# A change to a kernel

A Trainium2 kernel in raw Bass. Each change is traced through the code before it is run; then its result is given, and at the end why.

## The inputs

From the reference program:

~~~python
kernel_name = 'mk_seq_postln_d1_jaxref_r8_c759ae'
_drawn_inputs = setup_inputs
def setup_inputs(seed: int=0):
    np.random.seed(seed)
    _w = jnp.asarray
    def _L0_attn_setup():
        import jax, jax.numpy as jnp
        import numpy as np
        D_MODEL = 128
        N_HEADS = 16
        WINDOW = 32
        SEQ = 512
        BATCH = 1
        NEG_INF = -1e+30
        key = jax.random.key(seed)
        ks = jax.random.split(key, 5)
        scale = 0.02
        inp = {'x': jax.random.normal(ks[0], (BATCH, SEQ, D_MODEL), jnp.float32)}
        for i, name in enumerate(['Wq', 'Wk', 'Wv', 'Wo']):
            inp[name] = jax.random.normal(ks[1 + i], (D_MODEL, D_MODEL), jnp.float32) * scale
        for name in ['bq', 'bk', 'bv', 'bo']:
            inp[name] = jnp.zeros((D_MODEL,), jnp.float32)
        return inp
    _L0_attn_in = _L0_attn_setup()
    def _L0_ffn_setup():
        import jax, jax.numpy as jnp
        import numpy as np
        B, S, D, E, F, TOP_K = (4, 256, 128, 8, 512, 2)
        key = jax.random.key(seed)
        k0, k1, k2, k3 = jax.random.split(key, 4)
        init = lambda k, shape, fan: (jax.random.normal(k, shape, jnp.float32) / np.sqrt(fan)).astype(jnp.float32)
        return {'x': jax.random.normal(k0, (B, S, D), jnp.float32), 'gate_w': init(k1, (D, E), D), 'w1': init(k2, (E, D, F), D), 'b1': jnp.zeros((E, F), jnp.float32), 'w2': init(k3, (E, F, D), F), 'b2': jnp.zeros((E, D), jnp.float32)}
    _L0_ffn_in = _L0_ffn_setup()
    _d = {'L0_attn_x': _L0_attn_in['x'], 'L0_attn_Wq': _L0_attn_in['Wq'], 'L0_attn_bq': _L0_attn_in['bq'], 'L0_attn_Wk': _L0_attn_in['Wk'], 'L0_attn_bk': _L0_attn_in['bk'], 'L0_attn_Wv': _L0_attn_in['Wv'], 'L0_attn_bv': _L0_attn_in['bv'], 'L0_attn_Wo': _L0_attn_in['Wo'], 'L0_attn_bo': _L0_attn_in['bo'], 'L0_ffn_gate_w': _L0_ffn_in['gate_w'], 'L0_ffn_w1': _L0_ffn_in['w1'], 'L0_ffn_b1': _L0_ffn_in['b1'], 'L0_ffn_w2': _L0_ffn_in['w2'], 'L0_ffn_b2': _L0_ffn_in['b2']}
    _x0 = _d['L0_attn_x']
    _d['L0_attn_x'] = jax.random.normal(jax.random.fold_in(jax.random.key(seed), 1), (32, 256, 128), dtype=_x0.dtype)
    del _x0
    return _d
def setup_inputs(seed=0):
    import zlib
    import numpy as np
    out = dict(_drawn_inputs(seed))
    spreads = {'L0_attn_bq': (0.0, 0.8),
     'L0_attn_bk': (0.0, 0.8),
     'L0_attn_bv': (0.0, 0.1),
     'L0_attn_bo': (0.0, 0.1),
     'L0_ffn_b1': (0.0, 0.1),
     'L0_ffn_b2': (0.0, 0.1)}
    factors = {'L0_attn_Wq': 7.801, 'L0_attn_Wk': 7.443}
    for name, (base, spread) in spreads.items():
        noise = np.random.default_rng([zlib.crc32(name.encode()), seed]).standard_normal(out[name].shape)
        drawn = base * np.exp(spread * noise) if base else spread * noise
        out[name] = jnp.asarray(drawn.astype(out[name].dtype))
    for name, factor in factors.items():
        out[name] = (out[name] * factor).astype(out[name].dtype)
    return out
~~~

## The kernel

This version passes the check below. Parts that the changes do not touch are left out, as marked.

~~~python
import numpy as np
import concourse.bass as bass
from concourse import mybir
from contextlib import ExitStack
U32, I32 = mybir.dt.uint32, mybir.dt.int32
FP32, FP16, BF16 = mybir.dt.float32, mybir.dt.float16, mybir.dt.bfloat16
ALU = mybir.AluOpType
ACT = mybir.ActivationFunctionType
AX = mybir.AxisListType
P = 128
B, S, D = 32, 256, 128
H, HD, WINDOW = 16, 8, 32
TILES = B * S // P
TPB = S // P
NJ = P // WINDOW
KEYS = 2 * WINDOW
HALF = H // 2
UP = 64.0
SCORE_SCALE = float(HD) ** -0.5 / (UP * UP)
FAR = 65504.0
EPS = 1e-5
QT = 4
QUADS = TILES // QT
QS = QT * P
GH, GL = 8, 2
MR = 2 * WINDOW
KC = MR + 3 * GL * HD
VW = HD + 1
VC = 2 * 4 * VW
# ... lines 30 to 36 stand in the diff
BATCHES = list(zip(BATCH_START, BATCH_SIZES))
BIG = 1e30
ZEROED = 4
NE, F, TOPK = 8, 512, 2
TOKENS = B * S
NT = 256
NH = NT // P
FC = F // P
REGION = TOKENS + NT
SLOTS = TOKENS * TOPK // NT + NE - 1
ROW = 132
YW = D + NE
C_ID, C_E1 = 128, 129
NOWHERE = float((1 << 20) // TOKENS)
WUP = 256.0
BUP = 128.0
CH = 4
W_B1, W_B2, W_ALL = 4 * F, 4 * F + 2 * FC, 4 * F + 2 * FC + D
WBUFS, XBUFS, DBUFS, ZROWS, HBUFS = 5, 4, 6, 3, 3
# ... lines 56 to 60 left out
def view(ap, dims, offset=0):
    return bass.AP(tensor=ap.tensor, offset=ap.offset + offset, ap=[ap.ap[0]] + dims)
# ... lines 63 to 82 left out
def build(nc, x, xT_in_dram, wq, wk, wv, wo, bq, bk, bv, bo, gate_w, w1, b1, w2, b2, c_ident, c_kmask, c_qhot, c_tri, c_tab, out):
# ... lines 84 to 86 left out
    with ctx:
        def sb(name, shape, dt=FP32):
            return ctx.enter_context(nc.sbuf_tensor(name, shape, dt))
        def sem(name):
            return ctx.enter_context(nc.semaphore(name))
# ... lines 92 to 114 left out
        xT = sb("xT", [P, 3, QS])
        q_nat = sb("q_nat", [P, 2, 2, QS], FP16)
        k_nat = sb("k_nat", [P, 2, 2, QS], FP16)
        Q4 = sb("Q4", [P, 2, GH, QS], FP16)
        v_nat = sb("v_nat", [P, 2, QT, 2 * VC])
        VB = sb("VB", [P, 2, 2, QT * NJ, VC])
        KM_WORDS = 2 * H * (WINDOW + QS) // 2
        area = sb("area", [P, KM_WORDS])
        KM_flat = area[:, :].bitcast(FP16).rearrange("p (b h c) -> p b h c", b=2, h=H)
        KM = area[:, :].bitcast(FP16).rearrange("p (b g l c) -> p b l g c", b=2, g=GH, l=GL)
        taken = [0]
        def late(words, pattern, dt=FP32, **sizes):
            a = area[:, taken[0]:taken[0] + words]
            taken[0] += words
            return (a if dt == FP32 else a.bitcast(dt)).rearrange(pattern, **sizes)
        E = sb("E", [P, 2, H * KEYS])
        PT = sb("PT", [P, 2, 2, NJ, P])
        nmax = sb("nmax", [P, 2, H], BF16)
# ... lines 133 to 143 left out
        same = sb("same", [P, 8, NE])
        mark = sb("mark", [P, 8, NE])
        rest = sb("rest", [P, 8, NE])
        hot = [sb(n, [P, TOPK, 8, NE]) for n in ("hot_even", "hot_odd")]
# ... lines 148 to 153 left out
        padrow = sb("padrow", [P, NH, ROW])
        wall32 = sb("wall", [P, NE * W_ALL // 2])
        wall = wall32[:, :].bitcast(FP16).rearrange("p (e c) -> p e c", e=NE)
        wall_words = wall32[:, :].rearrange("p (e c) -> p e c", e=NE)
        b1_all = wall_words[:, :, W_B1 // 2:W_B2 // 2]
        w_up32 = sb("w_up32", [P, 2, F])
        b2h = wall[:, :, W_B2:W_ALL]
        b2raw = sb("b2raw", [64, NE, D])
# ... lines 162 to 180 left out
        xh, xl = (sb(n, [P, HBUFS, NT], FP16) for n in ("xh", "xl"))
        G = VB[:, :, :, :, :].rearrange("p q b n c -> p (q b n c)")[:, 0:2 * FC * NT].rearrange("p (b c t) -> p b c t", b=2, c=FC)
        Hh, Hl = (late(HBUFS * FC * NT // 2, "p (b c t) -> p b c t", FP16, b=HBUFS, c=FC) for n in range(2))
# ... lines 184 to 192 left out
        zin = late(ZBUFS * TOPK * CH * D, "p (b k n d) -> p b k n d", b=ZBUFS, k=TOPK, n=CH)
        yout = late(YBUFS * CH * D, "p (b n d) -> p b n d", b=YBUFS, n=CH)
        st2 = late(MBUFS * CH * 6, "p (b n d) -> p b n d", b=MBUFS, n=CH)
        mv2 = late(MBUFS * CH * 2, "p (b n d) -> p b n d", b=MBUFS, n=CH)
        rstd2 = late(MBUFS * CH, "p (b n) -> p b n", b=MBUFS)
        var2 = late(MBUFS * CH, "p (b n) -> p b n", b=MBUFS)
        nmr2 = late(MBUFS * CH, "p (b n) -> p b n", b=MBUFS)
        pS = ctx.enter_context(nc.psum_tensor("pS", [P, 2, 512], FP32))
        pT = ctx.enter_context(nc.psum_tensor("pT", [P, 2, 512], FP32))
        pO = ctx.enter_context(nc.psum_tensor("pO", [P, 2, 512], FP32))
        pC = ctx.enter_context(nc.psum_tensor("pC", [P, 512], FP32))
        pM = ctx.enter_context(nc.psum_tensor("pM", [P, 512], FP32))
        m_out = pM[:, 0:YW]
        m_rank = [pM[:, n:n + 8 * NE] for n in (256, 256 + 8 * NE)]
        vwin = nc.dram_tensor("vwin", (2, WINDOW + QS, 2 * VC), FP32, kind="Internal").ap()
        xs = nc.dram_tensor("xs", (NE * REGION + NT, ROW), FP32, kind="Internal").ap()
# ... lines 209 to 218 stand in the diff
        b2_zero = sem("b2_zero")
        proj_scaled = sem("proj_scaled")
        tables_cast = sem("tables_cast")
        setup_mm = sem("setup_mm")
        setup_rd = sem("setup_rd")
        bias_done = sem("bias_done")
        y_zero = sem("y_zero")
        bias_step = sem("bias_step")
        bias_split = sem("bias_split")
        k_full = sem("k_full")
        q_full = sem("q_full")
        v_full = sem("v_full")
        k_hi = sem("k_hi")
        q_hi = sem("q_hi")
        v_done = sem("v_done")
        k_split = sem("k_split")
# ... lines 235 to 264 left out
        w_in = [sem(f"w_in_{n}") for n in range(NE // 2)]
        b1_in = sem("b1_in")
# ... lines 267 to 269 left out
        b2_in = sem("b2_in")
        b2_done = sem("b2_done")
        pads_out = sem("pads_out")
        tail_out = sem("tail_out")
# ... lines 274 to 289 left out
        hl_done = sem("hl_done")
        z_full = sem("z_full")
        z_done = sem("z_done")
        dstf_done = sem("dstf_done")
        dst_done = sem("dst_done")
        zs_out = [sem(f"zs_out_{n}") for n in range(ZROWS)]
        z_in = [sem(f"z_in_{n}") for n in range(ZBUFS)]
        z0a_done = sem("z0a_done")
        z0b_done = sem("z0b_done")
        z1_done = sem("z1_done")
        sum_full = sem("sum_full")
        st2_done = sem("st2_done")
        mv2_done = sem("mv2_done")
        var2_done = sem("var2_done")
        rstd2_done = sem("rstd2_done")
        nmr2_done = sem("nmr2_done")
        yout_done = sem("yout_done")
# ... lines 307 to 312 stand in the diff
            return not isinstance(c, int) or 0 <= c < CHUNKS
        def by_twos(eng, step, total):
            for i in range(FILL):
                for u in range(2):
                    step(i, u)
            with eng.Fori(FILL, total // 2) as i:
                for u in range(2):
                    step(i, u)
            for u in range(2):
                step(total // 2, u)
            step(total // 2 + 1, 0)
        def expert_steps(step):
            for s in range(SLOTS + LAG_O + 1):
                step(s)
        def total(c):
            return (pS, pT)[c % 4 // 2][:, c % 2, :]
        @block.sync
        def _(sp):
            def load_x(g):
                if 0 <= g < QUADS:
                    reach(sp, proj_full, QT * (g - 2))
                    sp.dma_start(xT[:, g % 3, :], xT_in_dram[:, g * QS:(g + 1) * QS]).then_inc(xT_in[g % 3], 16)
                    sp.dma_start(Y[:, g * QT:(g + 1) * QT, 0:D], xt_dram[:, g * QT:(g + 1) * QT, :]).then_inc(y_in[g % 3], 16)
            for w, d in ((Wk, wk), (Wq, wq)):
                sp.dma_start(w[:, :], d).then_inc(proj_in, 16)
            for w, d in ((kb, bk), (qb, bq)):
                sp.dma_start(w[:, :], d.rearrange("(a b) -> a b", b=1)).then_inc(proj_in, 16)
            load_x(0)
            sp.dma_start(ident[:, :], c_ident).then_inc(consts_in, 16)
            sp.dma_start(stage[:, :], c_tri).then_inc(consts_in, 16)
            sp.dma_start(Wvg[:, 0:D], wv).then_inc(consts_in, 16)
            sp.dma_start(Wox[:, 0:D], wo).then_inc(consts_in, 16)
            sp.dma_start(Wg[:, :], gate_w).then_inc(consts_in, 16)
            sp.dma_start(tab[:, :], c_tab).then_inc(consts_in, 16)
            for w, d in ((vb_col, bv), (bo_col, bo)):
                sp.dma_start(w[:, :], d.rearrange("(a b) -> a b", b=1)).then_inc(consts_in, 16)
            sp.dma_start(bo_row[:, :], bo.rearrange("(a b) -> a b", a=1)).then_inc(consts_in, 16)
# ... lines 350 to 355 stand in the diff
                            r = MR + part * GL * HD + l * HD
                            sp.dma_start(KM[r:r + HD, g % 2, l, :, WINDOW:],
                                         k_nat[l * GH * HD:(l + 1) * GH * HD, g % 2, have, :]).then_inc(km_in[g % 2], 16)
            def spread_q(g):
                if 0 <= g < QUADS:
                    reach(sp, q_split, g + 1)
                    reach(sp, scores_full, 2 * QT * (g - 1))
                    for part, have in enumerate((0, 1, 0)):
                        r = MR + part * GL * HD
                        sp.dma_start(Q4[r:r + GL * HD, g % 2, :, :], q_nat[:, g % 2, have, :]).then_inc(q4_in[g % 2], 16)
            def spread_v(g, h):
                if 0 <= g < QUADS:
                    p, r = g % 2, WINDOW + h * QS // 2
                    reach(sp, v_done, 2 * g + h + 1)
                    for n in range(2):
                        reach(sp, vb_in[p][n], 32 * (g // 2))
                    sp.dma_start(vwin[p, r:r + QS // 2, :].rearrange("(n t) c -> t n c", n=QT // 2),
                                 v_nat[:, p, h * QT // 2:(h + 1) * QT // 2, :]).then_inc(vwin_out[p][h], 16)
            def gather_v(g, h):
                if 0 <= g < QUADS:
                    p, m, r = g % 2, h * QT * NJ // 2, h * QS // 2
                    reach(sp, vwin_out[p][h], 16 * (g // 2 + 1))
                    reach(sp, pv_full, 2 * QT * (g - 1))
                    for b in range(2):
                        sp.dma_start(VB[64 * b:64 * b + 64, p, b, m:m + QT * NJ // 2, :],
                                     view(vwin[p, r:r + 2 * WINDOW, b * VC:(b + 1) * VC], [[WINDOW * 2 * VC, QT * NJ // 2], [1, VC]])).then_inc(vb_in[p][h], 16)
# ... lines 382 to 388 stand in the diff
            sp.wait_ge(vpad_out, 32)
            sp.wait_ge(vb_zero, 1)
# ... lines 391 to 403 stand in the diff
                spread_q(g + 1)
# ... lines 405 to 414 stand in the diff
                sp.dma_start(xs[bass.ds(row, NT), :].rearrange("(n p) c -> p n c", p=P), padrow[:, :, :]).then_inc(pads_out, 16)
            sp.wait_ge(table_done, 1)
            sp.wait_ge(b1_in, 16)
            sp.wait_ge(w_lo, 2 * NE)
            sp.wait_ge(b2_done, 2)
            def load_rows(s):
                if in_steps(s):
                    row = sp.value_load(start_i[0:1, s:s + 1], min_val=0, max_val=NE * REGION)
                    reach(sp, dstf_done, s - XBUFS + 1)
                    sp.dma_start(xg[:, s % XBUFS, :, :], xs[bass.ds(row, NT), :].rearrange("(n p) c -> p n c", p=P)).then_inc(xg_in[s % XBUFS], 16)
            def load_weights(s):
                if in_steps(s):
                    e = sp.value_load(expert_i[0:1, s:s + 1], min_val=0, max_val=NE - 1)
                    reach(sp, z_full, s - WBUFS + 1)
                    sp.dma_start(wbuf32[:, s % WBUFS, :], wall_words[:, bass.ds(e, 1), :].rearrange("p a c -> p (a c)")).then_inc(wb_in[s % WBUFS], 16)
            load_weights(0)
            load_weights(1)
# ... lines 432 to 434 left out
            sp.wait_ge(tail_out, 16)
# ... lines 436 to 450 left out
                    sp.dma_start(out_t[:, c * CH:(c + 1) * CH, :], yout[:, c % YBUFS, :, :]).then_inc(yout_out[c % YBUFS], 16)
            for c in range(ZBUFS):
                load_chunk(c)
            for c in range(CHUNKS):
                load_chunk(c + ZBUFS)
                store_chunk(c)
            for n in range(YBUFS):
                sp.wait_ge(yout_out[n], 16 * ((CHUNKS + YBUFS - 1 - n) // YBUFS))
        @block.gpsimd
        def _(pool):
            pool.memset(ones_row[:, :], 1.0).then_inc(zeroed, 1)
            pool.memset(neg_half[:, :], -0.5).then_inc(zeroed, 1)
            pool.memset(eps[:, :], EPS).then_inc(zeroed, 1)
            pool.memset(padrow[:, :, :], 0.0).then_inc(pad_zero, 1)
            pool.wait_ge(pad_zero, 1)
            pool.memset(padrow[:, :, C_ID:C_ID + 1], NOWHERE).then_inc(zeroed, 1)
            pool.memset(v_nat[:, :, :, :], 1.0).then_inc(v_ones, 1)
# ... lines 468 to 473 stand in the diff
                nc.gpsimd.tensor_tensor(var_eps[:, k % 2, 0:size], mv[:, t0:t0 + size, 1], view(eps[:, :], [[0, size]]), ALU.add).then_inc(var_done, 1)
                reach(pool, var_done, k + 1)
                nc.gpsimd.tensor_tensor(rstd[:, t0:t0 + size], var_eps[:, k % 2, 0:size], view(neg_half[:, :], [[0, size]]), ALU.pow).then_inc(rstd_done, 1)
            def dispatch(t, k, s):
                reach(pool, pos_done, k + 1)
                reach(pool, y_done, t + 1)
                for c in range(TOPK):
                    if live(s):
                        reach(pool, scores_full, 2 * s + c + 1)
                    nc.gpsimd.indirect_dma_start(xs, bass.IndirectOffsetOnAxis(ap=pos[:, c, t:t + 1], axis=0),
                                                 Y[:, t, 0:ROW], None).then_inc(rows_out[t % BODY], 16)
            for s in range(LAST):
                for k, (t0, size) in enumerate(BATCHES):
                    if ready(k) == s:
                        root_of(k)
                for k, (t0, size) in enumerate(BATCHES):
# ... lines 490 to 495 left out
                    reach(pool, dst_done, j + 1)
                    reach(pool, z_done, j + 1)
                    for n in range(NH):
                        nc.gpsimd.indirect_dma_start(zs, bass.IndirectOffsetOnAxis(ap=dst[:, u, n:n + 1], axis=0), zrow[:, v, n, :], None,
                                                     bounds_check=TOPK * TOKENS - 1, oob_is_err=False).then_inc(zs_out[v], 16)
            expert_steps(scatter)
            for c in range(CHUNKS + 1):
                if in_chunks(c):
                    u = c % ZBUFS
                    reach(pool, z_in[u], 16 * (c // ZBUFS + 1))
                    nc.gpsimd.tensor_tensor(zin[:, u, 1, :, :], zin[:, u, 1, :, :], view(wts[:, c * CH:(c + 1) * CH, 1], [[TOPK, CH], [0, D]]),
                                            ALU.mult).then_inc(z1_done, 1)
                g = c - 1
                if in_chunks(g):
                    reach(pool, var2_done, g + 1)
                    reach(pool, yout_done, g - MBUFS + 1)
# ... lines 512 to 522 stand in the diff
                    return
                p = g % 2
                if part == 0:
                    reach(act, k_full, g + 1)
                    reach(act, km_in[p], 16 * 3 * GL * (g // 2))
                    nc.scalar.activation(k_nat[:, p, 0, :], pC[:, :], ACT.Identity, bias=kb[:, :]).then_inc(k_hi, 1)
                elif part == 1:
                    reach(act, q_full, g + 1)
                    reach(act, q4_in[p], 16 * 3 * (g // 2))
                    nc.scalar.activation(q_nat[:, p, 0, :], pC[:, :], ACT.Identity, bias=qb[:, :]).then_inc(q_hi, 1)
                else:
                    n = 2 * (part - 2)
                    reach(act, v_full, 2 * g + part - 1)
                    act.wait_ge(v_ones, 1)
                    reach(act, vwin_out[p][part - 2], 16 * (g // 2))
                    both = pC[:, :].rearrange("p (n c) -> p n c", n=2)
                    nc.scalar.copy(v_nat[:, p, n:n + 2, :].rearrange("p n (h c) -> p n h c", c=VW)[:, :, :, 0:HD], both[:, :, 0:D].rearrange("p n (h d) -> p n h d", d=HD))
                    nc.scalar.copy(Y[:, g * QT + n:g * QT + n + 2, D:YW], both[:, :, D:YW]).then_inc(v_done, 1)
            def turned():
                act.wait_ge(setup_mm, 2)
                nc.scalar.copy(E[:, 0, 0:P], pO[:, 0, 0:P]).then_inc(setup_rd, 1)
            def folded():
                act.wait_ge(setup_mm, 3)
                nc.scalar.copy(Wox[:, D:YW], pO[:, 1, 0:NE]).then_inc(setup_rd, 1)
            def biased():
                act.wait_ge(setup_mm, 4)
                nc.scalar.copy(bias[:, :], pT[:, 0, 0:YW]).then_inc(bias_done, 1)
            def probs(t):
                if live(t):
                    for a in range(2):
                        reach(act, probsT_full, 2 * t + a + 1)
                        reach(act, pv_full, 2 * (t - 1))
                        nc.scalar.copy(PT[:, t % 2, a, :, :].rearrange("p j q -> p (j q)"), pT[:, a, :]).then_inc(probsT_done, 1)
# ... lines 556 to 559 left out
                    nc.scalar.activation(E[:, t % 2, a * 512:(a + 1) * 512], pS[:, a, :], ACT.Exp, scale=SCORE_SCALE).then_inc(exp_done, 1)
            def split_high(s):
                k, rest = divmod(s - SPLIT_FROM, SPLIT_EVERY)
                if rest == 0 and 0 <= k < 2 * NE:
                    e, n = k // 2, k % 2
                    up = w_up32[:, k % 2, :]
                    act.wait_ge(w_in[e // 2], 32)
                    reach(act, w_lo, k - 1)
                    nc.scalar.mul(up, wall_words[:, e, n * F:(n + 1) * F], WUP).then_inc(w_up, 1)
                    reach(act, w_up, k + 1)
                    nc.scalar.copy(wall[:, e, 2 * n * F:(2 * n + 1) * F], up).then_inc(w_hi, 1)
            for s in range(FIRST, LAST):
                if s == FIRST + 2:
                    turned()
                    folded()
                if s == FIRST + 3:
                    biased()
# ... lines 577 to 582 stand in the diff
            for e in range(1, NE, 2):
                row = act.value_load(pad_i[0:1, e:e + 1], min_val=0, max_val=NE * REGION)
                act.dma_start(xs[bass.ds(row, NT), :].rearrange("(n p) c -> p n c", p=P), padrow[:, :, :]).then_inc(pads_out, 16)
            act.wait_ge(diff_done, 1)
            nc.scalar.activation(wtmp[:, 1, :], wtmp[:, 0, :], ACT.Exp).then_inc(exp2_done, 1)
            act.wait_ge(exp2_done, 1)
            nc.scalar.activation(wtmp[:, 3, 0:1], wtmp[:, 1, 0:1], ACT.Gelu)
            act.wait_ge(table_done, 1)
            def expert(s):
                if in_steps(s):
                    reach(act, xgT_full, s + 1)
                    nc.scalar.mul(xh[:, s % HBUFS, :], pC[:, 0:NT], UP).then_inc(xh_done, 1)
                z = s - LAG_O
                if in_steps(z):
                    u, v = z % 2, z % ZROWS
                    reach(act, z_full, z + 1)
                    reach(act, zs_out[v], 16 * NH * (z // ZROWS))
                    nc.scalar.mul(zrow[:, v, :, :].rearrange("p n d -> p (n d)"), pO[:, u, 0:NH * D], 1 / (UP * WUP)).then_inc(z_done, 1)
                g = s - LAG_H
                if in_steps(g):
# ... lines 603 to 605 left out
                    for half in range(2):
                        reach(act, h_full, 2 * g + half + 1)
                        for k in range(2):
                            c = 2 * half + k
                            last = nc.scalar.activation(G[:, w, c, :], bank[:, half, k * NT:(k + 1) * NT], ACT.Gelu, scale=1 / (UP * WUP),
                                                        bias=b1_now[:, g % WBUFS, c:c + 1])
                    last.then_inc(gelu_done, 1)
            expert_steps(expert)
            for c in range(CHUNKS + 2):
                if in_chunks(c):
                    u = c % ZBUFS
                    reach(act, z_in[u], 16 * (c // ZBUFS + 1))
                    for n in range(ZA):
                        last = nc.scalar.activation(zin[:, u, 0, n, :], zin[:, u, 0, n, :], ACT.Identity, scale=wts[:, c * CH + n, 0:1])
                    last.then_inc(z0a_done, 1)
                g = c - 2
                if in_chunks(g):
                    w, v = g % YBUFS, g % MBUFS
                    reach(act, nmr2_done, g + 1)
                    reach(act, yout_out[w], 16 * (g // YBUFS))
                    for n in range(CH):
                        last = nc.scalar.activation(yout[:, w, n, :], total(g)[:, n * D:(n + 1) * D], ACT.Identity,
                                                    scale=rstd2[:, v, n:n + 1], bias=nmr2[:, v, n:n + 1])
# ... lines 629 to 635 stand in the diff
            nc.vector.memset(carry[:, :, :], 0.0).then_inc(tables_cast, 1)
            def tables():
                dve.wait_ge(consts_in, 16 * 9)
                nc.vector.tensor_copy(ident16[:, :], ident[:, :]).then_inc(tables_cast, 1)
                nc.vector.tensor_copy(tri[:, :], stage[:, :]).then_inc(tables_cast, 1)
            def centre():
                dve.wait_ge(setup_mm, 1)
                nc.vector.tensor_tensor(Wgc[:, :], Wg[:, :], pM[:, 0:NE], ALU.subtract).then_inc(setup_rd, 1)
            def bias_parts():
                dve.wait_ge(bias_done, 1)
                steps = [0]
                def then(ins):
                    steps[0] += 1
                    ins.then_inc(bias_step, 1)
                    dve.wait_ge(bias_step, steps[0])
                then(nc.vector.memset(bias3[:, :], 0.0))
                then(nc.vector.tensor_copy(bias_part[:, 0, :], bias[:, :]))
# ... lines 653 to 658 left out
            def biases():
                dve.wait_ge(b2_zero, 2)
                dve.wait_ge(b2_in, 32)
                nc.vector.memset(ones2[:, :], UP * WUP / BUP)
                nc.vector.tensor_scalar(b2h[0:64, :, :], b2raw[:, :, :], BUP, None, ALU.mult).then_inc(b2_done, 1)
                dve.wait_ge(b2_done, 1)
                nc.vector.scalar_tensor_tensor(out=b2h[32:64, :, :], in0=b2raw[32:64, :, :], scalar=BUP, in1=b2h[32:64, :, :],
# ... lines 666 to 671 left out
            def residual(t):
                if live(t):
                    reach(dve, y_in[t // QT % 3], 16 * (t // QT // 3 + 1))
                    reach(dve, v_done, 2 * (t // QT) + t % QT // 2 + 1)
# ... lines 676 to 683 left out
            def inverse(t):
                if live(t):
                    reach(dve, pv_full, 2 * (t + 1))
                    nc.vector.reciprocal(rec[:, t % 2, :], view(pO[:, t % 2, :], [[VW, 4 * NJ]], HD)).then_inc(rec_done, 1)
            def normalise(t):
                if live(t):
                    reach(dve, rec_done, t + 1)
                    nc.vector.tensor_tensor(O2[:, t % 2, :, :, :].rearrange("p a j (b d) -> p (a j b) d", d=HD),
                                            view(pO[:, t % 2, :], [[VW, 4 * NJ], [1, HD]]),
                                            view(rec[:, t % 2, :], [[1, 4 * NJ], [0, HD]]), ALU.mult).then_inc(norm_done, 1)
# ... lines 694 to 698 left out
            def split_low(s):
                g, part = s // QT + 1, s % QT
# ... lines 701 to 711 left out
            def weight_low(s):
                k, rest = divmod(s - 1 - SPLIT_FROM, SPLIT_EVERY)
                if rest == 0 and 0 <= k < 2 * NE:
                    e, n = k // 2, k % 2
                    reach(dve, w_hi, k + 1)
                    nc.vector.tensor_tensor(wall[:, e, (2 * n + 1) * F:(2 * n + 2) * F], w_up32[:, k % 2, :], wall[:, e, 2 * n * F:(2 * n + 1) * F],
# ... lines 718 to 729 left out
            def first_choice_high(k):
                t0, size = BATCHES[k]
                logit = Y[:, t0:t0 + size, D:YW]
                rev = view(tab[:, T_REV:T_REV + NE], [[0, size], [1, NE]])
                over = lambda column: view(column, [[1, size], [0, NE]])
# ... lines 735 to 738 left out
            def first_choice_low(k):
                t0, size = BATCHES[k]
                logit = Y[:, t0:t0 + size, D:YW]
                rev = view(tab[:, T_REV:T_REV + NE], [[0, size], [1, NE]])
                over = lambda column: view(column, [[1, size], [0, NE]])
# ... lines 744 to 748 left out
            def second_choice(k):
                t0, size = BATCHES[k]
                rev = view(tab[:, T_REV:T_REV + NE], [[0, size], [1, NE]])
                over = lambda column: view(column, [[1, size], [0, NE]])
# ... lines 753 to 766 left out
            def positions(k):
                t0, size = BATCHES[k]
                reach(dve, rank_full, k + 1)
                nc.vector.tensor_tensor(where[:, 0:size, :], m_rank[k % 2][:, 0:size * NE].rearrange("p (t e) -> p t e", e=NE),
                                        view(tab[:, T_BASE:T_BASE + NE], [[0, size], [1, NE]]), ALU.add).then_inc(rank_read, 1)
                dve.wait_ge(rank_read, k + 1)
                chained(nc.vector.tensor_tensor(picked[:, :, 0:size, :], hot[k % 2][:, :, 0:size, :], view(where[:, 0, :], [[0, TOPK], [NE, size], [1, NE]]), ALU.mult))
                with nc.allow_low_precision(reason="whole numbers below 2 ** 24"):
                    nc.vector.tensor_reduce(out=pos[:, :, t0:t0 + size], in_=picked[:, :, 0:size, :], axis=AX.X, op=ALU.add).then_inc(pos_done, 1)
            for s in range(FIRST, LAST):
# ... lines 777 to 786 left out
                normalise(s - 2)
                row_max(s, 1)
                turn(s - 2)
                moments(s - 3)
                weight_low(s)
                for k, (t0, size) in enumerate(BATCHES):
                    if chosen(k) == s:
                        first_choice_high(k)
                    if chosen(k) + parts(k) // 4 == s:
                        first_choice_low(k)
                    if chosen(k) + parts(k) // 2 == s:
                        second_choice(k)
                    if chosen(k) + parts(k) - 1 == s:
                        tally(k)
                    per = size if parts(k) == 1 else 1
                    n = (s - chosen(k)) * per
                    if 0 <= n < size:
# ... lines 804 to 816 stand in the diff
                made[0] += 1
                ins.then_inc(table, 1)
                dve.wait_ge(table, made[0])
            dve.wait_ge(count_full, 1)
            then(nc.vector.tensor_copy(count[:, :], pC[:, 0:NE]))
            then(nc.vector.tensor_tensor(pad_f[:, :], count[:, :], tab[:, T_BASE:T_BASE + NE], ALU.add))
            nc.vector.tensor_copy(pad_i[:, :], pad_f[:, :]).then_inc(pad_done, 1)
            then(nc.vector.tensor_scalar(nt_i[:, :], count[:, :], float(NT - 1), None, ALU.add))
            then(nc.vector.tensor_scalar(nt_s[:, :], nt_i[:, :], NT.bit_length() - 1, None, ALU.logical_shift_right))
            then(nc.vector.tensor_copy(nt[:, :], nt_s[:, :]))
            then(nc.vector.tensor_tensor_scan(ntc[:, :], view(ones_f[:, :], [[0, NE]]), nt[:, :], 0.0, ALU.mult, ALU.add))
            then(nc.vector.tensor_tensor(past[:, :, :], view(tab[:, T_SLOT:T_SLOT + SLOTS], [[0, NE], [1, SLOTS]]),
                                         view(ntc[:, :], [[1, NE], [0, SLOTS]]), ALU.is_ge))
            then(nc.vector.tensor_reduce(out=expert[:, :], in_=past[:, :, :].rearrange("p e s -> p s e"), axis=AX.X, op=ALU.add))
            then(nc.vector.tensor_scalar(expert_i[:, :], expert[:, :], float(NE - 1), None, ALU.min))
            then(nc.vector.tensor_scalar(step_rows[:, :], nt[:, :], -float(NT), float(REGION), ALU.mult, ALU.add))
            then(nc.vector.tensor_tensor(past[:, :, :], past[:, :, :], view(step_rows[:, :], [[1, NE], [0, SLOTS]]), ALU.mult))
            then(nc.vector.tensor_reduce(out=start_f[:, 0, :], in_=past[:, :, :].rearrange("p e s -> p s e"), axis=AX.X, op=ALU.add))
            then(nc.vector.tensor_tensor(start_f[:, 1, :], start_f[:, 0, :], tab[:, T_SLOT + SLOTS:T_SLOT + 2 * SLOTS], ALU.add))
            nc.vector.tensor_scalar(start_i[:, :], start_f[:, 1, :], float(NE * REGION), None, ALU.min).then_inc(table_done, 1)
# ... lines 837 to 842 left out
            def expert_low(s):
                if in_steps(s):
# ... lines 845 to 850 left out
                    nc.vector.scalar_tensor_tensor(out=xl[:, u, :], in0=pC[:, 0:NT], scalar=UP, in1=xh[:, u, :],
# ... lines 852 to 866 left out
            for c in range(CHUNKS + 2):
                if in_chunks(c):
                    u = c % ZBUFS
                    reach(dve, z_in[u], 16 * (c // ZBUFS + 1))
                    for n in range(ZA, CH):
                        last = nc.vector.tensor_scalar(zin[:, u, 0, n, :], zin[:, u, 0, n, :], wts[:, c * CH + n, 0:1], None, ALU.mult)
                    last.then_inc(z0b_done, 1)
                g = c - 1
                if in_chunks(g):
                    v = g % MBUFS
                    reach(dve, sum_full, g + 1)
                    for n in range(CH):
                        last = nc.vector.bn_stats(st2[:, v, n, :], total(g)[:, n * D:(n + 1) * D])
                    last.then_inc(st2_done, 1)
                    reach(dve, st2_done, g + 1)
                    reach(dve, nmr2_done, g - MBUFS + 1)
                    for n in range(CH):
                        last = nc.vector.bn_aggr(mv2[:, v, n, :], st2[:, v, n, :])
                    last.then_inc(mv2_done, 1)
# ... lines 886 to 896 left out
        def _(pe):
            def projections(s):
                g, part = s // QT + 1, s % QT
# ... lines 900 to 910 left out
                else:
# ... lines 912 to 915 left out
                    for m in range(2):
                        last = nc.tensor.matmul(pC[:, 256 * m:256 * m + YW], x_at[:, (n + m) * P:(n + m + 1) * P], Wvg[:, :], start=True, stop=True, skip_group_check=True)
                    last.then_inc(v_full, 1)
            def centre():
                pe.wait_ge(consts_in, 16 * 9)
                pe.wait_ge(tables_cast, 5)
                pe.wait_ge(zeroed, ZEROED)
                nc.tensor.matmul(pM[:, 0:NE], mean_w[:, :], Wg[:, :], start=True, stop=True).then_inc(setup_mm, 1)
                nc.tensor.transpose(pO[:, 0, 0:P], Wox[:, 0:D], ident[:, :]).then_inc(setup_mm, 1)
            def fold():
                pe.wait_ge(setup_rd, 2)
                nc.tensor.matmul(pO[:, 1, 0:NE], E[:, 0, 0:P], Wgc[:, :], start=True, stop=True).then_inc(setup_mm, 1)
            def make_bias():
                pe.wait_ge(setup_rd, 3)
                nc.tensor.matmul(pT[:, 0, 0:YW], view(vb_col[:, :], [[0, P]]), Wox[:, :], start=True, stop=False, skip_group_check=True)
                nc.tensor.matmul(pT[:, 0, 0:D], ones_row[:, :], bo_row[:, :], start=False, stop=True, skip_group_check=True)
                nc.tensor.matmul(pT[:, 0, D:YW], view(bo_col[:, :], [[0, P]]), Wgc[:, :], start=False, stop=True, skip_group_check=True).then_inc(setup_mm, 1)
# ... lines 933 to 940 stand in the diff
                    for n in range(GH // 2):
                        gh = GH // 2 * a + n
                        for j in range(NJ):
                            c = (t % QT) * P + j * WINDOW
                            last = nc.tensor.matmul(pS[32 * j:32 * j + 32, a, n * GL * KEYS:(n + 1) * GL * KEYS], Q4[0:KC, g % 2, gh, c:c + WINDOW],
                                                    KM[0:KC, g % 2, :, gh, c:c + KEYS], start=n == 0, stop=True, skip_group_check=True)
                    last.then_inc(scores_full, 1)
            def turn_probs(t, a):
                if live(t):
                    reach(pe, exp_done, 2 * t + a + 1)
                    reach(pe, probsT_done, 2 * (t - 1) + a + 1)
                    for hp in range(4):
                        k = 4 * a + hp
                        last = nc.tensor.transpose(view(pT[:, a, :], [[P, NJ], [1, WINDOW]], hp * WINDOW), E[:, t % 2, k * P:(k + 1) * P], ident[:, :])
                    last.then_inc(probsT_full, 1)
            def shift(t, a):
                if live(t):
                    reach(pe, nmax_done, 2 * t + a + 1)
                    nc.tensor.matmul(pS[:, a, :], ident16[:, :], view(nmax[:, t % 2, a * HALF:(a + 1) * HALF], [[1, HALF], [0, KEYS]]),
                                     start=False, stop=True, skip_group_check=True).then_inc(shifted, 1)
            def weigh(t, a):
                if live(t):
                    g = t // QT
                    reach(pe, probsT_done, 2 * t + a + 1)
                    reach(pe, norm_done, t - 1)
                    reach(pe, vb_in[g % 2][t % QT // 2], 32 * (g // 2 + 1))
                    for j in range(NJ):
                        for hp in range(4):
                            values = view(VB[:, g % 2, 0, (t % QT) * NJ + j, :], [[NJ * QT * VC, 2], [1, VW]], (4 * a + hp) * VW)
                            last = nc.tensor.matmul(pO[32 * hp:32 * hp + 32, t % 2, (a * NJ + j) * OC:(a * NJ + j + 1) * OC],
                                                    PT[:, t % 2, a, j, hp * WINDOW:(hp + 1) * WINDOW], values, start=True, stop=True, skip_group_check=True)
                    last.then_inc(pv_full, 1)
            def project(t):
                if live(t):
                    g, c = t // QT, (t % QT) * P
# ... lines 976 to 980 left out
            def rank(k):
# ... lines 982 to 989 left out
                nc.tensor.matmul(m_rank[k % 2][:, 0:size * NE], ones16[:, :], view(carry[:, k % 4, :], [[0, size], [1, NE]]),
                                 start=False, stop=True, skip_group_check=True).then_inc(rank_full, 1)
            for s in range(FIRST, LAST):
                if s == FIRST + 2:
                    centre()
                if s == FIRST + 3:
# ... lines 996 to 1004 left out
                if s == FIRST + 2:
# ... lines 1006 to 1022 left out
            def expert(s):
                if in_steps(s):
                    reach(pe, xg_in[s % XBUFS], 16 * (s // XBUFS + 1))
                    reach(pe, xl_done, s)
                    for n in range(NH):
                        last = nc.tensor.transpose(pC[:, n * P:(n + 1) * P], xg[:, s % XBUFS, n, 0:D], ident[:, :])
                    last.then_inc(xgT_full, 1)
                g = s - LAG_H
                if in_steps(g):
                    w = g % HBUFS
                    bank = (pS, pT)[g % 2]
                    wts1 = wbuf[:, g % WBUFS, 0:2 * F].rearrange("p (m f) -> p m f", m=2)
# ... lines 1035 to 1037 left out
                    for c in range(FC):
                        o = bank[:, c // 2, (c % 2) * NT:(c % 2 + 1) * NT]
                        for m, (part, xp) in enumerate(((0, xh), (0, xl), (1, xh))):
                            last = nc.tensor.matmul(o, wts1[:, part, c * P:(c + 1) * P], xp[:, w, :], start=m == 0, stop=m == 2)
                        if c % 2:
                            last.then_inc(h_full, 1)
                z = s - LAG_Z
                if in_steps(z):
                    u, v = z % 2, z % HBUFS
                    wts2 = wbuf[:, z % WBUFS, 2 * F:4 * F].rearrange("p (m c d) -> p m c d", m=2, c=FC)
                    reach(pe, hl_done, z + 1)
                    reach(pe, z_done, z - 1)
                    for n in range(NH):
                        o = pO[:, u, n * D:(n + 1) * D]
                        nc.tensor.matmul(o, ones2[:, :], wbuf[:, z % WBUFS, W_B2:W_ALL], start=True, stop=False)
                        for c in range(FC):
                            for hp, part in ((Hh, 0), (Hh, 1), (Hl, 0)):
                                last = nc.tensor.matmul(o, hp[:, v, c, n * P:(n + 1) * P], wts2[:, part, c, :],
                                                        start=False, stop=(c == FC - 1 and part == 0 and hp is Hl))
                    last.then_inc(z_full, 1)
# ... lines 1058 to 1067 left out
def constants():
    r, k = np.arange(WINDOW)[:, None], np.arange(WINDOW)[None, :]
    later = np.where(k > r, -FAR, 0)
    kmask = np.zeros((2, WINDOW, 1 + QT * NJ, WINDOW))
    qhot = np.zeros((2, WINDOW, QT * NJ, WINDOW))
    for m in range(-1, QT * NJ):
        kmask[m % 2, :, 1 + m] = later
        kmask[(m + 1) % 2, :, 1 + m] = -FAR if (m + 1) % (S // WINDOW) == 0 else -FAR - later
        if m >= 0:
            qhot[m % 2, :, m] = FAR * np.eye(WINDOW)
# ... lines 1078 to 1080 left out
    tab = np.concatenate([(r * TILES + t[None]) / TOKENS, wide(e * REGION), wide(NE - e),
                          wide(steps), wide(steps * NT)], 1).astype(np.float32)
    return {"tri": np.triu(np.ones((P, P), np.float32), 1), "tab": tab, "ident": np.eye(P, dtype=np.float32),
            "kmask": kmask.reshape(MR, -1).astype(np.float16), "qhot": qhot.reshape(MR, -1).astype(np.float16)}
def kernel(**inputs):
# ... lines 1086 to 1089 left out
    by_low = lambda w: np.ascontiguousarray(w.reshape(-1, GH, GL, HD).transpose(0, 2, 3, 1).reshape(w.shape))
    arrays = {"x": a["L0_attn_x"], "xT_in_dram": np.ascontiguousarray(a["L0_attn_x"].reshape(TOKENS, D).T),
# ... lines 1092 to 1098 left out
              "b1": np.ascontiguousarray(a["L0_ffn_b1"].reshape(NE, FC, P).transpose(2, 0, 1)),
              "w2": np.ascontiguousarray(a["L0_ffn_w2"].reshape(NE, FC, P, D).transpose(2, 0, 1, 3).reshape(P, NE, FC * D)),
              "b2": a["L0_ffn_b2"]}
# ... lines 1102 to 1108 left out
~~~

## The check

Each version is built for the chip and then run in the instruction-level simulator with its race detector on. The run must end, and the outputs must be finite and agree with the reference within bounds. A version can fail by a data race, a semaphore race, a deadlock, NaN or inf, wrong values, a read of memory that it has not written, or a refusal by the build. The simulator fills memory that was never written with NaN and refuses most reads of bytes that still belong to an earlier tile.

## Change 1, to the kernel above

~~~diff
--- before.py
+++ after.py
@@ -30,7 +30,7 @@
 OC = 2 * VW
 BODY, FILL = 4, 3
 FIRST, LAST = -QT, TILES + 5
-SPLIT_FROM, SPLIT_EVERY = 2 * QT, 2
+SPLIT_FROM, SPLIT_EVERY = 3 * QT, 2
 BATCH_SIZES = [8] * 5 + [4] * 4 + [2] * 4
 URGENT, QUICK = 2, 6
 BATCH_START = [sum(BATCH_SIZES[:k]) for k in range(len(BATCH_SIZES))]
@@ -209,10 +209,13 @@
         zs = nc.dram_tensor("zs", (TOPK * TOKENS, D), FP32, kind="Internal").ap()
         proj_in = sem("proj_in")
         consts_in = sem("consts_in")
-        masks_in = [sem("masks_in_even"), sem("masks_in_odd")]
+        kmask_in = sem("kmask_in")
+        qhot_in = sem("qhot_in")
+        masks_even = sem("masks_even")
+        masks_odd = sem("masks_odd")
         xT_in = [sem(f"xT_in_{n}") for n in range(3)]
         y_in = [sem(f"y_in_{n}") for n in range(3)]
-        km_zero = sem("km_zero")
+        km_zero = [sem("km_zero_even"), sem("km_zero_odd")]
         zeroed = sem("zeroed")
         pad_zero = sem("pad_zero")
         vb_zero = sem("vb_zero")
@@ -307,6 +310,12 @@
         yout_out = [sem(f"yout_out_{n}") for n in range(YBUFS)]
         rows_out = [sem(f"rows_out_{n}") for n in range(BODY)]
         block = ctx.enter_context(nc.Block())
+        first_mask = KM_flat[0:MR, 0, 0, :]
+        first_hot = Q4[0:MR, 0, 0, :]
+        def mask_heads(b, lo, hi):
+            return KM_flat[0:MR, b, lo:hi, :], view(first_mask, [[0, hi - lo], [1, WINDOW + QS]])
+        def hot_groups(b, lo, hi):
+            return Q4[0:MR, b, lo:hi, :], view(first_hot, [[0, hi - lo], [1, QS]])
         def in_steps(s):
             return not isinstance(s, int) or 0 <= s < SLOTS
         def in_chunks(c):
@@ -350,6 +359,7 @@
             def spread_k(g):
                 if 0 <= g < QUADS:
                     reach(sp, k_split, g + 1)
+                    sp.wait_ge(km_zero[g % 2], 1)
                     reach(sp, scores_full, 2 * QT * (g - 1))
                     for part, have in enumerate((0, 0, 1)):
                         for l in range(GL):
@@ -382,7 +392,6 @@
             sp.wait_ge(zeroed, ZEROED)
             for p in range(2):
                 sp.dma_start(vwin[p, 0:WINDOW, :], padrow[0:WINDOW, :, :].rearrange("t n c -> t (n c)")[:, 0:2 * VC]).then_inc(vpad_out, 16)
-            sp.wait_ge(km_zero, 1)
             spread_k(0)
             spread_q(0)
             load_x(1)
@@ -391,13 +400,6 @@
             for h in range(2):
                 spread_v(0, h)
                 gather_v(0, h)
-            sp.dma_start(KM_flat[0:MR, 1, :, :], view(c_kmask, [[0, H], [1, WINDOW + QS]])).then_inc(masks_in[1], 16)
-            sp.dma_start(Q4[0:MR, 1, :, :], view(c_qhot, [[0, GH], [1, QS]])).then_inc(masks_in[1], 16)
-            sp.dma_start(b1_all, b1).then_inc(b1_in, 16)
-            sp.wait_ge(b2_zero, 2)
-            for row in (0, 32):
-                sp.dma_start(b2raw[row:row + 1, :, :], b2.rearrange("(a e) d -> a e d", a=1)).then_inc(b2_in, 16)
-            sp.dma_start(xs[NE * REGION:NE * REGION + NT, :].rearrange("(n p) c -> p n c", p=P), padrow[:, :, :]).then_inc(tail_out, 16)
             for g in range(QUADS):
                 spread_k(g + 1)
                 load_x(g + 2)
@@ -405,10 +407,16 @@
                 for h in range(2):
                     spread_v(g + 1, h)
                     gather_v(g + 1, h)
-                if g < NE // 2:
-                    e = 2 * g
+                if g == 5:
+                    sp.dma_start(b1_all, b1).then_inc(b1_in, 16)
+                    sp.wait_ge(b2_zero, 2)
+                    for row in (0, 32):
+                        sp.dma_start(b2raw[row:row + 1, :, :], b2.rearrange("(a e) d -> a e d", a=1)).then_inc(b2_in, 16)
+                    sp.dma_start(xs[NE * REGION:NE * REGION + NT, :].rearrange("(n p) c -> p n c", p=P), padrow[:, :, :]).then_inc(tail_out, 16)
+                if 1 <= g <= NE // 2:
+                    e = 2 * (g - 1)
                     for n, w in enumerate((w1, w2)):
-                        sp.dma_start(wall_words[:, e:e + 2, n * F:(n + 1) * F], w[:, e:e + 2, :]).then_inc(w_in[g], 16)
+                        sp.dma_start(wall_words[:, e:e + 2, n * F:(n + 1) * F], w[:, e:e + 2, :]).then_inc(w_in[g - 1], 16)
             sp.wait_ge(pad_done, 1)
             for e in range(0, NE, 2):
                 row = sp.value_load(pad_i[0:1, e:e + 1], min_val=0, max_val=NE * REGION)
@@ -468,6 +476,17 @@
             pool.memset(VB[:, :, :, :, :], 0.0).then_inc(vb_zero, 1)
             pool.memset(b2h, 0.0).then_inc(b2_zero, 1)
             pool.memset(b2raw[:, :, :], 0.0).then_inc(b2_zero, 1)
+            pool.wait_ge(b2_zero, 2)
+            pool.memset(area[MR:P, KM_WORDS // 2:], 0.0).then_inc(km_zero[1], 1)
+            pool.wait_ge(km_zero[1], 1)
+            pool.wait_ge(kmask_in, 16)
+            for h in range(H):
+                nc.gpsimd.tensor_copy(*mask_heads(1, h, h + 1)).then_inc(masks_odd, 1)
+                pool.wait_ge(masks_odd, h + 1)
+            pool.wait_ge(qhot_in, 16)
+            for gh in range(GH):
+                nc.gpsimd.tensor_copy(*hot_groups(1, gh, gh + 1)).then_inc(masks_odd, 1)
+                pool.wait_ge(masks_odd, H + gh + 1)
             def root_of(k):
                 t0, size = BATCHES[k]
                 reach(pool, mv_done, t0 + size)
@@ -512,11 +531,16 @@
                     nc.gpsimd.tensor_tensor(rstd2[:, g % MBUFS, :], var2[:, g % MBUFS, :], view(neg_half[:, :], [[0, CH]]), ALU.pow).then_inc(rstd2_done, 1)
         @block.scalar
         def _(act):
+            act.dma_start(first_mask, c_kmask).then_inc(kmask_in, 16)
+            act.dma_start(first_hot, c_qhot).then_inc(qhot_in, 16)
             act.wait_ge(proj_in, 16 * 4)
             for w in (Wk[:, :], kb[:, :], Wq[:, :], qb[:, :]):
                 nc.scalar.mul(w, w, UP).then_inc(proj_scaled, 1)
-            act.dma_start(KM_flat[0:MR, 0, :, :], view(c_kmask, [[0, H], [1, WINDOW + QS]])).then_inc(masks_in[0], 16)
-            act.dma_start(Q4[0:MR, 0, :, :], view(c_qhot, [[0, GH], [1, QS]])).then_inc(masks_in[0], 16)
+            act.wait_ge(kmask_in, 16)
+            nc.scalar.copy(*mask_heads(0, H // 2, H)).then_inc(masks_even, 1)
+            def hot_even():
+                act.wait_ge(qhot_in, 16)
+                nc.scalar.copy(*hot_groups(0, 1, GH)).then_inc(masks_even, 1)
             def split_of(s):
                 g, part = s // QT + 1, s % QT
                 if not 0 <= g < QUADS:
@@ -577,6 +601,8 @@
                 probs(s - 1)
                 exps(s, 0)
                 split_of(s)
+                if s == FIRST:
+                    hot_even()
                 exps(s, 1)
                 split_high(s)
             act.wait_ge(pad_done, 1)
@@ -629,7 +655,9 @@
                     last.then_inc(yout_done, 1)
         @block.vector
         def _(dve):
-            nc.vector.memset(area[MR:P, :], 0.0).then_inc(km_zero, 1)
+            nc.vector.memset(area[MR:P, 0:KM_WORDS // 2], 0.0).then_inc(km_zero[0], 1)
+            dve.wait_ge(kmask_in, 16)
+            nc.vector.tensor_copy(*mask_heads(0, 1, H // 2)).then_inc(masks_even, 1)
             nc.vector.memset(mean_w[:, :], 1.0 / D).then_inc(tables_cast, 1)
             nc.vector.memset(ones_f[:, :], 1.0)
             nc.vector.memset(ones16[:, :], 1.0).then_inc(tables_cast, 1)
@@ -804,13 +832,12 @@
                         for t in range(t0 + n, t0 + min(size, n + per)):
                             layer_norm(t, k)
                 split_low(s)
-                if s == FIRST:
+                if s == FIRST + 1:
                     tables()
-                if s == FIRST + 1:
                     centre()
                 if s == FIRST + 3:
                     bias_parts()
-                if s == 2:
+                if s == 32:
                     biases()
             made = [0]
             def then(ins):
@@ -933,8 +960,10 @@
             def scores(t, a):
                 if live(t):
                     g = t // QT
-                    if t % QT == 0 and g < 2:
-                        pe.wait_ge(masks_in[g], 32)
+                    if t == 0:
+                        pe.wait_ge(masks_even, 3)
+                    if t == QT:
+                        pe.wait_ge(masks_odd, H + GH)
                     reach(pe, km_in[g % 2], 16 * 3 * GL * (g // 2 + 1))
                     reach(pe, q4_in[g % 2], 16 * 3 * (g // 2 + 1))
                     reach(pe, exp_done, 2 * (t - 1) + a + 1)
~~~

### Trace

1. Hunks in order.
   - `SPLIT_FROM` goes from 8 to 12.
   - Semaphores: `masks_in` is replaced by `kmask_in`, `qhot_in`, `masks_even` and `masks_odd`, and `km_zero` becomes a pair.
   - Helpers `first_mask`, `first_hot`, `mask_heads` and `hot_groups` are new.
   - SP: `spread_k` waits on `km_zero[g % 2]`. The single `km_zero` wait and the two odd mask DMAs go. The b1, b2 and tail DMAs move to g == 5, and the weight loads to g 1..4.
   - Pool: clears the second half of `area` and copies the odd masks.
   - ACT: two small DMAs, a copy of heads 8..15, and `hot_even` at s == FIRST.
   - DVE: clears the first half of `area` and copies heads 1..7. `tables` moves to FIRST+1 and `biases` to s == 32.
   - PE: `scores` has new waits.

2. Shapes. `KM_WORDS` is 2\*16\*544/2 = 8704 words, so half is 4352 words = 8704 fp16 = 16 heads \* 544. `area[MR:P, 0:4352]` is therefore exactly b=0, and the rest b=1. `c_kmask` is (2\*32, 17\*32) = 64 x 544, matching `first_mask`. `c_qhot` is 64 x 512, matching `first_hot`.

3. Does `view` on a bitcast access pattern keep fp16? It builds an AP from `ap.tensor`, `ap.offset` and `ap.ap[0]`. The dtype is part of the tensor handle, and the offset is 0 for b=0, head 0. The partition step comes from the sliced pattern itself. For lo=8, hi=16 the source is [[row,64],[0,8],[1,544]] against a destination of [64,8,544]; for one head it is [0,1],[1,544]. Nothing printed contradicts this reading.

4. Coverage. Even heads: 0 by DMA, 1..7 by DVE, 8..15 by ACT. Even hot groups: 0 by DMA, 1..7 by ACT. Odd: Pool copies heads 0..15 and groups 0..7. No destination contains its source, so the overlap warning for the 2-port Vector modes does not apply. The values are 0 and ±65504 in fp16, and they survive an fp32 datapath exactly.

5. Who orders the reads of head 0? DVE, ACT and Pool each hold `wait_ge(kmask_in, 16)` before their copies. One DMA increments that semaphore, so 16 means that it has landed. `qhot_in` is waited for by ACT in `hot_even` and by Pool. Nothing rewrites rows 0:64 of these buffers in the main loop, because `spread_k` and `spread_q` begin at row MR = 64.

6. PE side. `masks_even` receives ACT 1, DVE 1 and `hot_even` 1, three in all. The wait for 3 needs every increment, so the unordered order of the two engines cannot meet it early. `masks_odd` gets 16 + 8 = 24, and the wait is `H + GH` = 24. Pool's waits in between follow each increment on the same engine, so they stand at h+1 and H+gh+1. The DMA-written head 0 and group 0 are covered because ACT waited for both before its counted copies. g ≥ 2 comes after both waits in PE order.

7. Zero rows. `spread_k(0)` waits for `km_zero[0]`, `spread_k(1)` for `km_zero[1]`. PE reads KM rows 64..111, including the zero slots, after `km_in`, whose DMAs follow those waits. Could SP block on `km_zero[1]` for ever? Pool needs only its own `b2_zero` and earlier memsets before that clear, and nothing from SP. `v_ones`, `vb_zero`, `zeroed` and `b2_zero` are all incremented before the new Pool block, so none of SP's early waits hangs on the copies. Pool's following wait on `kmask_in` is fed by the first ACT instruction.

8. `hot_even` sits after `split_of(FIRST)`. That call waits for `k_full` 1 from PE projections, which need no mask. PE asks for `masks_even` only at t == 0. No cycle arises.

9. `tables` at FIRST+1. `tables_cast` still totals `mean_w` 1, `ones16` 1, `carry` 1 and tables 2 = 5. PE `centre` at FIRST+2 waits for 5, and DVE `centre` waits for `setup_mm` 1. DVE issues `tables` just before it, and already had to wait for PE at this very place, after `split_low(FIRST+1)`. Nothing printed in PE before `centre` waits for `tables_cast`. `consts_in` has nine DMAs: ident, stage, Wvg, Wox, Wg, tab, two columns and `bo_row`. The first `ident16` use printed is `shift`, at t ≥ 0.

10. Weights. SP at g=1 issues the loads for `w_in[0]` after `spread_v(2, 1)`, which needs `v_done` 6. Quad 2 is made at s = 4..7. It also needs `scores_full` 8 and `pv_full` 8 (four tiles done). ACT first waits for `w_in[0]` at s = 12, so SP is not held by that wait. k = 4, 8, 12 fall at s = 20, 28, 36, against quads 3, 4, 5 made by s = 11, 15, 19. Each index gets 2 \* 16 = 32, as `act.wait_ge(w_in[e // 2], 32)` asks. The last `weight_low`, k = 15, is at 1 + 12 + 30 = 43, below LAST = 69, so `w_lo` can still reach 16.

11. `biases` at s = 32 waits for `b2_in` 32. SP issues it at g = 5 after `spread_k(6)` (`k_split` 7, quad 6, s = 20..23), `load_x(7)` (`proj_full` 20) and `gather_v(6, 1)` (`pv_full` 40). These concern tiles up to 19 and steps up to about 24, so DVE at 32 is past them all. The `b2_zero` wait moved with the DMAs. Lines 666 to 671 are left out, but their position only moves later. The later `sp.wait_ge(b2_done, 2)` and `b1_in` waits remain in front of the `wbuf` loads.

12. Does moving b1, b2 or the weights collide in `wall`? Weights take words 0..2F per expert, b1 starts at word 2F, and `b2h` follows at W_B2. All three are disjoint. The tail DMA still follows the `zeroed` wait on SP, and `tail_out` 16 is still awaited. Each region has TOKENS + NT rows, so no pad reaches the tail.

13. Does the late reuse of `area` meet a copy still reading `first_mask`? The last Pool read is counted in `masks_odd`, which PE awaits at t = QT before its scores. Late tiles come after `table_done`, far behind that chain.

14. Engine legality: all copies are SBUF to SBUF at start partition 0, the clears start at 64 for 64 partitions, and no PSUM is touched by Pool. The riskiest new access is PE's read of odd masks written by Pool, closed by `pe.wait_ge(masks_odd, H + GH)`. The prediction is a pass. What remains open is how the builder treats `view` over the bitcast, and the left-out lines.

Verdict before the run: it passes the check (chance of passing: 86 in 100).

### Result

The version passed the check. It also gave the right result on a Trainium2 chip.

## Why change 1 passed

A near version failed with a data race:

~~~text
RaceCondition: Serialization hazard (Pool instruction with Q7 core 4 writing SBUF partitions 64-79 then Pool instruction with Q7 core 0 writing SBUF partitions 64-79): the earlier instruction is Pool instruction #12 and engine Pool is only synchronized with Pool instructions through #8 when the current instruction issues; two Q7 cores both reading, or both writing, the same 16 SBUF partitions at the same time can corrupt data and hang the Pool engine (seen on trn2 hardware). Make the Pool engine wait for the earlier instruction's completion before it issues the current one.
Earlier instruction:
[cut]
~~~

From that version to this one:

~~~diff
--- before.py
+++ after.py
@@ -477,12 +477,15 @@
             pool.memset(b2h, 0.0).then_inc(b2_zero, 1)
             pool.memset(b2raw[:, :, :], 0.0).then_inc(b2_zero, 1)
+            pool.wait_ge(b2_zero, 2)
             pool.memset(area[MR:P, KM_WORDS // 2:], 0.0).then_inc(km_zero[1], 1)
+            pool.wait_ge(km_zero[1], 1)
             pool.wait_ge(kmask_in, 16)
             for h in range(H):
-                nc.gpsimd.tensor_copy(*mask_heads(1, h, h + 1))
+                nc.gpsimd.tensor_copy(*mask_heads(1, h, h + 1)).then_inc(masks_odd, 1)
+                pool.wait_ge(masks_odd, h + 1)
             pool.wait_ge(qhot_in, 16)
             for gh in range(GH):
-                last = nc.gpsimd.tensor_copy(*hot_groups(1, gh, gh + 1))
-            last.then_inc(masks_odd, 1)
+                nc.gpsimd.tensor_copy(*hot_groups(1, gh, gh + 1)).then_inc(masks_odd, 1)
+                pool.wait_ge(masks_odd, H + gh + 1)
             def root_of(k):
                 t0, size = BATCHES[k]
@@ -961,5 +964,5 @@
                         pe.wait_ge(masks_even, 3)
                     if t == QT:
-                        pe.wait_ge(masks_odd, 1)
+                        pe.wait_ge(masks_odd, H + GH)
                     reach(pe, km_in[g % 2], 16 * 3 * GL * (g // 2 + 1))
                     reach(pe, q4_in[g % 2], 16 * 3 * (g // 2 + 1))
~~~

The easiest place to break was the Pool clear `pool.memset(area[MR:P, KM_WORDS // 2:], 0.0)`, which the old kernel left to VectorE. It starts at partition 64 (MR = 64), and by the message's rule the Q7 cores count from the operand's start, so core 0 writes partitions 64-79. The memsets before it start at 0, where core 4 writes 64-79. The near version had no wait between them: Pool was synchronized only through #8 while #12 was still open.

The message does not name #12's buffer. Likely it is the `b2h` memset: `b2raw` has 64 partitions and never reaches 64-79. `pool.wait_ge(b2_zero, 2)` covers both, and the skill's GPSIMD page says completion needs all eight cores and that consecutive Pool instructions are no barrier.

`pool.wait_ge(km_zero[1], 1)` guards the other direction, towards later full-height Pool work starting at 0, such as `root_of`. The mask copies touch partitions 0-63 and are disjoint from the clear. The wait after each copy separates instructions that all start at 0; whether it is needed was not run. The changed PE count, `H + GH` = 24, matches 16 + 8 increments.

The trace in hindsight. The forecast was right, but its reasons only partly reach the risk. Step 7 lists Pool's waits solely as a deadlock question, and step 14 notes that the clears "start at 64" without asking which Q7 core then writes 64-79; it names the PE read as riskiest instead. Step 6 is false in "ACT waited for both before its counted copies": the heads 8..15 copy is counted after the `kmask_in` wait alone, and `qhot_in` is waited for in `hot_even`; the total of 3 still covers both. Recounted and sound: 24 copies, `tables_cast` 5, last `weight_low` at s = 43. The pass settles step 3's doubt about `view` over the bitcast. Steps 9 and 11 partly rested on left-out lines.

To carry over. When an operation with a non-zero start partition is moved onto Pool, check for a completion wait or an explicit drain between it and each other Pool instruction, adjacent or not, whose start partition differs and which reads, or writes, the same 16 partitions as it does, since different Q7 cores then serve the same 16 partitions.
